# Causal attention plus expert-choice mixture of experts over normalized tokens

A Trainium2 kernel in raw Bass, and a series of changes to it. Each change is traced through the code, then its result is given.

The kernel normalizes the tokens, projects queries, keys, values and router scores, and lets each expert pick a quarter of the tokens by a bitwise threshold search. The main loop then runs one attention batch and one expert per step: TensorE forms scores and expert products, ScalarE takes exponentials and tanh, Pool masks `probs` and issues the indirect gathers and scatter-adds, and VectorE empties `misc_ps`. Many small products share the one PSUM tensor `misc_ps`; TensorE raises `misc_full` when a use is filled, VectorE raises `misc_free` when it is emptied, and `USES` fixes the order of these uses so that `use` and `misc_base` can turn a name into a count. Expert results are added into `acc` in DRAM, read back as `sums` at the end and combined into the output. All ordering between engines is by explicit semaphores.

## The inputs

The reference program's inputs, by name, type and shape:

~~~text
L0_attn_x: float32 [8, 256, 128]
L0_attn_W1: float32 [128, 384]
L0_attn_b1: float32 [384]
L0_attn_Wp: float32 [128, 128]
L0_attn_bp: float32 [128]
L0_ffn_wg: float32 [128, 8]
L0_ffn_w1: float32 [8, 128, 256]
L0_ffn_w3: float32 [8, 128, 256]
L0_ffn_w2: float32 [8, 256, 128]
~~~

## The kernel

This version passes the check below. Parts that the changes do not touch are left out, as marked.

~~~python
from contextlib import ExitStack
import concourse.bass as bass
from concourse import mybir
ALU = mybir.AluOpType
ACT = mybir.ActivationFunctionType
F32 = mybir.dt.float32
BF16 = mybir.dt.bfloat16
I32 = mybir.dt.int32
U32 = mybir.dt.uint32
AX_X = mybir.AxisListType.X
P = 128
HEADS = 16
TOP_BIT = 29
CAND_START = 1 << TOP_BIT
def attention_moe_block(nc, x, w_qk, b_qk, w_v, b_v, w_p, b_p, w_gate, w1, w3, w2, out):
    B, S, E = x.shape
    NE, _, HID = w1.shape
    TOKENS = B * S
    TILES = TOKENS // P
    CAP = TOKENS // 4
    SLOT_TILES = CAP // P
    HC = HID // P
    D = E // HEADS
    CHUNK = 512
    CT = CHUNK // P
    CHUNKS = TOKENS // CHUNK
    PARTS = 3
    GROUPS = 6
    KS = GROUPS * D
    KM = KS + PARTS
    ROW = E + NE
    INV_SQRT_D = float(D) ** -0.5
    MASKED = -1.0e6
# ... lines 34 to 36 left out
    with ExitStack() as ctx:
        def sb(name, shape, dt=F32):
            return ctx.enter_context(nc.sbuf_tensor(name, shape, dt))
        def bank(name):
            return ctx.enter_context(nc.psum_tensor(name, [P, 512], F32))
        def sem(name):
            return ctx.enter_context(nc.semaphore(name))
        table = nc.dram_tensor("token_table", (TOKENS, ROW), F32).ap()
        acc = nc.dram_tensor("expert_sum", (TOKENS, E), F32).ap()
        qk_dram = nc.dram_tensor("qk_parts", (2, PARTS, 2, P // 2, TOKENS), BF16).ap()
# ... lines 47 to 184 left out
        counted = sem("counted")
        count_ps = sem("count_ps")
        rejected = sem("rejected")
        next_up = sem("next_up")
        pick = sem("pick")
        gt_eq_up = sem("gt_eq_up")
        taken_up = sem("taken_up")
        rank_e_up = sem("rank_e_up")
        before_up = sem("before_up")
        tok_counted = sem("tok_counted")
        pick_ps = sem("pick_ps")
        slots_ps = sem("slots_ps")
        tok_up = sem("tok_up")
        qk_in = [[sem(f"qk_in{b}{hp}") for hp in range(2)] for b in range(2)]
        v_up = sem("v_up")
        nat_full = sem("nat_full")
        nat_max = sem("nat_max")
        m_step = sem("m_step")
        m_in = sem("m_in")
        tr_full = sem("tr_full")
        exp_up = sem("exp_up")
        probs_up = sem("probs_up")
        pv_quads = sem("pv_quads")
        oT_up = sem("oT_up")
        misc_full = sem("misc_full")
        misc_free = sem("misc_free")
        post_step = sem("post_step")
        idx_up = sem("idx_up")
        gathered = [sem("gathered0"), sem("gathered1")]
        ew_in = [sem("ew_in0"), sem("ew_in1")]
        scaled_up = sem("scaled_up")
        ff_full = sem("ff_full")
        tanh_up = sem("tanh_up")
        silu_up = sem("silu_up")
        hid_up = sem("hid_up")
        scattered = sem("scattered")
        sums_in = [sem(f"sums_in{c}") for c in range(CHUNKS)]
        result_up = sem("result_up")
        stored = sem("stored")
        USES = {
            "first": ("m0", "xgT", "mT", "y"),
            "mid": ("xgT", "o0", "mT", "a0", "pr0", "o1", "a1", "y", "pr1"),
            "last": ("xgT", "o0", "a0", "pr0", "o1", "a1", "y", "pr1"),
            "end": ("o0", "a0", "pr0", "o1", "a1", "pr1"),
        }
        def misc_base(n):
            return len(USES["first"]) + len(USES["mid"]) * (n - 1)
        def use(n, kind, name):
            at = USES[kind].index(name)
            if kind == "first":
                return at
            if kind == "end":
                return misc_base(B - 1) + len(USES["last"]) + at
            return misc_base(n) + at
        block = ctx.enter_context(nc.Block())
        @block.sync
        def _(sp):
            def load_experts(e, par):
                sp.dma_start(w1_sb[:, par, :], w1[e]).then_inc(ew_in[par], 16)
                sp.dma_start(w3_sb[:, par, :], w3[e]).then_inc(ew_in[par], 16)
                sp.dma_start(w2_sb[:, par], w2[e].rearrange("(c p) n -> p c n", p=P)).then_inc(ew_in[par], 16)
            def load_qk(n, par, hp):
                tok = bass.ds(n * S, S)
                row = 64 * hp
                for part, copies in ((0, 3), (1, 2), (2, 1)):
                    q = qk_dram[0, part, hp].rearrange("(d j) t -> d j t", j=8)[:, :, tok]
                    sp.dma_start(q_aug[row:row + copies * D, par],
                                 q.unsqueeze(0).broadcast_to([copies, D, 8, S])).then_inc(qk_in[par][hp], 16)
                    k = qk_dram[1, 0:copies, hp].rearrange("g (d j) t -> g d j t", j=8)[:, :, :, tok]
                    sp.dma_start(k_aug[row:row + copies * D, par], k).then_inc(qk_in[par][hp], 16)
                    row += copies * D
            def load_m(par, uses):
                sp.wait_ge(misc_free, uses + 1)
                for hp in range(2):
                    sp.dma_start(q_aug[64 * hp + KS:64 * hp + KM, par],
                                 mT[24 * hp:24 * hp + 24, :]).then_inc(m_in, 16)
            for c in range(CHUNKS):
                sp.dma_start(x_nat[:, CT * c:CT * c + CT], x_tok[:, CT * c:CT * c + CT]).then_inc(x_in[c], 16)
                if c == 0:
                    sp.dma_start(wqk_sb[:], w_qk).then_inc(w_in, 16)
                    sp.dma_start(bqk_sb[:], b_qk).then_inc(w_in, 16)
                    sp.dma_start(wvg_sb[:, 0:E], w_v).then_inc(w_in, 16)
                    sp.dma_start(wvg_sb[:, E:ROW], w_gate).then_inc(w_in, 16)
                    sp.dma_start(bv_sb[:], b_v.partition_broadcast(P)).then_inc(w_in, 16)
            sp.dma_start(bp_sb[:], b_p.partition_broadcast(P)).then_inc(wp_in, 16)
            sp.dma_start(wp_sb[:], w_p).then_inc(wp_in, 16)
            load_experts(0, 0)
            for c in range(CHUNKS):
                sp.wait_ge(part2_up, c + 1)
                for t in range(2):
                    sp.dma_start(qk_dram[t].rearrange("g hp r t -> (hp r) g t")[:, :, c * CHUNK:(c + 1) * CHUNK],
                                 qk_parts[:, c % 2, t]).then_inc(parts_out[c % 2], 16)
            sp.wait_ge(aug_ready, 1)
            sp.wait_ge(parts_out[0], 32 * (CHUNKS // 2))
            sp.wait_ge(parts_out[1], 32 * (CHUNKS // 2))
            for n in range(2):
                for hp in range(2):
                    load_qk(n, n, hp)
            sp.wait_ge(scores_up, 1)
            sp.dma_start(table.rearrange("(t p) r -> p t r", p=P), xn[:]).then_inc(table_out, 16)
            sp.wait_ge(x_bias_up, 1)
            sp.dma_start(acc.rearrange("(t p) e -> p t e", p=P), x_bias[:]).then_inc(acc_out, 16)
            load_m(0, use(0, "first", "m0"))
            def batch(n, par, is_first=False, load_next=True):
                if not is_first:
                    sp.wait_ge(misc_full, misc_base(n))
                load_experts(n + 1, 1 - par)
                if load_next:
                    sp.wait_ge(tr_full, 12 * n + 6)
                    load_qk(n + 2, par, 0)
                load_m(1 - par, use(n, "first" if is_first else "mid", "mT"))
                if load_next:
                    sp.wait_ge(tr_full, 12 * n + 12)
                    load_qk(n + 2, par, 1)
            batch(0, 0, is_first=True)
            with sp.Fori(0, (B - 2) // 2 - 1) as i:
                batch(2 * i + 1, 1)
                batch(2 * i + 2, 0)
            batch(B - 3, 1)
            batch(B - 2, 0, load_next=False)
            sp.wait_ge(scattered, 16 * SLOT_TILES * NE)
            sp.wait_ge(acc_out, 16)
            for c in range(CHUNKS):
                sp.dma_start(sums[:, CT * c:CT * c + CT],
                             acc.rearrange("(t p) e -> p t e", p=P)[:, CT * c:CT * c + CT]).then_inc(sums_in[c], 16)
            for c in range(CHUNKS):
                sp.wait_ge(result_up, c + 1)
                sp.dma_start(out_tok[:, CT * c:CT * c + CT], result[:, CT * c:CT * c + CT]).then_inc(stored, 16)
            sp.wait_ge(stored, 16 * CHUNKS)
        @block.gpsimd
        def _(pool):
            pool.memset(ones[:], 1.0).then_inc(consts_up, 1)
            pool.memset(ones16[:], 1.0).then_inc(consts_up, 1)
            pool.memset(zero16[:], 0.0).then_inc(consts_up, 1)
            pool.memset(neg_half[:], -0.5).then_inc(consts_up, 1)
            pool.wait_ge(consts_up, 4)
            pool.affine_select(out=ident[:], in_=ones[:], compare_op=ALU.is_equal, fill=0.0, base=0,
                               pattern=[[1, P]], channel_multiplier=-1).then_inc(consts_up, 1)
            pool.affine_select(out=ident16[:], in_=ones[:], compare_op=ALU.is_equal, fill=0.0, base=0,
                               pattern=[[1, P]], channel_multiplier=-1).then_inc(consts_up, 1)
            pool.affine_select(out=exp_of_row[:].rearrange("e (t f) -> e t f", f=NE),
                               in_=ones[0:NE].rearrange("e (t f) -> e t f", f=NE),
                               compare_op=ALU.is_equal, fill=0.0, base=0,
                               pattern=[[0, TILES], [1, NE]], channel_multiplier=-1).then_inc(consts_up, 1)
            for c in range(CHUNKS):
                pool.wait_ge(mv_up, CT * (c + 1))
# ... lines 331 to 335 left out
                if c == 1:
                    pool.affine_select(out=causal16[:], in_=zero16[:], compare_op=ALU.is_ge, fill=MASKED, base=0,
                                       pattern=[[0, 4], [-1, P]], channel_multiplier=1).then_inc(consts_up, 1)
            pool.memset(k_aug[:], -1.0).then_inc(aug_ready, 1)
            pool.memset(v_aug[:], 0.0).then_inc(aug_ready, 1)
            pool.wait_ge(aug_ready, 2)
            pool.memset(v_aug[:, :, :, :, D:D + 1], 1.0).then_inc(aug_ready, 1)
            pool.iota(slot_row[:], pattern=[[1, CAP]], base=0, channel_multiplier=0,
                      allow_small_or_imprecise_dtypes=True).then_inc(consts_up, 1)
            pool.iota(slot_col[:], pattern=[[P, SLOT_TILES]], base=0, channel_multiplier=1,
                      allow_small_or_imprecise_dtypes=True).then_inc(consts_up, 1)
            pool.iota(exponents[:], pattern=[[-1, TOP_BIT + 1]], base=127 + TOP_BIT,
                      channel_multiplier=0).then_inc(consts_up, 1)
            pool.wait_ge(const_sb, 2)
            pool.affine_select(out=prior16[:], in_=same16[:], compare_op=ALU.is_gt, fill=0.0, base=0,
                               pattern=[[1, P]], channel_multiplier=-1).then_inc(pool_ready, 1)
            pool.wait_ge(wp_in, 32)
            for c in range(CHUNKS):
                pool.wait_ge(x_in[c], 16)
            pool.tensor_tensor(x_bias[:], x_nat[:], bp_sb[:].unsqueeze(1).broadcast_to([P, TILES, E]),
                               ALU.add).then_inc(x_bias_up, 1)
            def settle():
                pool.nop(nofuse=True)
            def copy_v(n, par):
                for u in range(2):
                    pool.tensor_copy(v_aug[:, par, u, :, 0:D],
                                     v_nat[:, bass.ds(2 * n + u, 1), :].rearrange("p o (h d) -> p (o h) d", d=D)
                                     ).then_inc(v_up, 1)
            def gather(e, par):
                pool.tensor_copy(idx[:, par, :], tok_index[:, bass.ds(e, 1), :].rearrange("p o s -> p (o s)")
                                 ).then_inc(idx_up, 1)
                pool.wait_ge(idx_up, e + 1)
                settle()
                for s in range(SLOT_TILES):
                    pool.indirect_dma_start(
                        out=xg[:, par, s, :], out_offset=None, in_=table[:, :],
                        in_offset=bass.IndirectOffsetOnAxis(ap=idx[:, par, s:s + 1], axis=0)
                    ).then_inc(gathered[par], 16)
            def scatter(e, par, uses):
                pool.wait_ge(misc_free, uses)
                if not (isinstance(e, int) and e == 0):
                    pool.wait_ge(scattered, 16 * SLOT_TILES * e)
                settle()
                for s in range(SLOT_TILES):
                    pool.indirect_dma_start(
                        out=acc[:, :], out_offset=bass.IndirectOffsetOnAxis(ap=idx[:, par, s:s + 1], axis=0),
                        in_=y_sb[:, par, s, :], in_offset=None, compute_op=ALU.add
                    ).then_inc(scattered, 16)
            pool.wait_ge(vg_up, TILES)
            pool.wait_ge(aug_ready, 3)
            copy_v(0, 0)
            pool.wait_ge(table_out, 16)
            pool.wait_ge(acc_out, 16)
            pool.wait_ge(tok_up, 1)
            gather(0, 0)
            def mask_unit(n, q, j):
                pool.wait_ge(exp_up, 12 * n + 3 * q + j + 1)
                settle()
                v = probs[:, (3 * q + j) % 6, :]
                if j < 2:
                    v, heads = v.rearrange("p (h k) -> p h k", h=2)[:, :, 0:P], 2
                else:
                    v, heads = v.rearrange("p (h k) -> p h k", h=4), 4
                pool.affine_select(out=v, in_=v, compare_op=ALU.is_ge, fill=0.0, base=0,
                                   pattern=[[0, heads], [1, P]], channel_multiplier=-1).then_inc(probs_up, 1)
            def batch(n, par, kind):
                for q in range(4):
                    for j in range(3):
                        mask_unit(n, q, j)
                    if q == 0 and kind != "first":
                        scatter(n - 1, 1 - par, misc_base(n))
                    if q == 2 and kind != "last":
                        if kind != "first":
                            pool.wait_ge(scattered, 16 * SLOT_TILES * n)
                            pool.wait_ge(pv_quads, 4 * n)
                        copy_v(n + 1, 1 - par)
                        gather(n + 1, 1 - par)
            batch(0, 0, "first")
            with pool.Fori(0, (B - 2) // 2) as i:
                batch(2 * i + 1, 1, "mid")
                batch(2 * i + 2, 0, "mid")
            batch(B - 1, 1, "last")
            scatter(NE - 1, 1, use(B - 1, "last", "y") + 1)
        @block.scalar
        def _(act):
            for c in range(CHUNKS):
                act.wait_ge(xT_ps, c + 1)
                act.activation(xnT[:, c * CHUNK:(c + 1) * CHUNK], nat_ps[c % 2][:], ACT.Copy).then_inc(xT_up, 1)
                act.wait_ge(qk_ps, 2 * c + 2)
                if c == 0:
                    act.wait_ge(w_in, 80)
                else:
                    act.wait_ge(part2_up, c)
                act.activation(qk_f[:, 1], tr_ps[1][:], ACT.Identity, bias=bqk_sb[:, 1:2]).then_inc(k_f_up, 1)
# ... lines 430 to 438 left out
            def exp_unit(n, q, j, kind):
                act.wait_ge(tr_full, 12 * n + 3 * q + j + 1)
                if j == 0 and not (kind == "first" and q < 2):
                    act.wait_ge(pv_quads, 4 * n + q - 1)
                act.activation(probs[:, (3 * q + j) % 6, :], tr_ps[(3 * q + j) % 2][:], ACT.Exp).then_inc(exp_up, 1)
            def take_o(n, half, par):
                act.wait_ge(pv_quads, 4 * n + 2 * half + 2)
                act.activation(oT[:, par, 2 * half:2 * half + 2, :], pv_ps[:].rearrange("p (q t) -> p q t", q=2),
                               ACT.Copy).then_inc(oT_up, 1)
            def tanh(e, c, kind):
                act.wait_ge(ff_full, 4 * e + 2 * c + 1)
                if not (kind == "first" and c == 0):
                    act.wait_ge(silu_up, 2 * e + c)
                act.activation(tanh_g[:], ff_ps[0][:], ACT.Tanh, scale=0.5).then_inc(tanh_up, 1)
            def batch(n, par, kind):
                for q in range(4):
                    for j in range(3):
                        exp_unit(n, q, j, kind)
                    if q == 0 and kind != "first":
                        take_o(n - 1, 1, 1 - par)
                    if q == 1:
                        tanh(n, 0, kind)
                    if q == 2:
                        if kind != "first":
                            act.wait_ge(misc_full, misc_base(n))
                        take_o(n, 0, par)
                        tanh(n, 1, kind)
# ... lines 466 to 472 left out
        def _(dve):
            def normalize(c):
                dve.wait_ge(x_in[c], 16)
                tiles = range(CT * c, CT * c + CT)
                for t in tiles:
                    dve.bn_stats(stats[:, t, :], x_nat[:, t, :]).then_inc(stats_up, 1)
                for t in tiles:
                    dve.wait_ge(stats_up, t + 1)
                    dve.bn_aggr(mean_var[:, t, :], stats[:, t, :]).then_inc(mv_up, 1)
                dve.wait_ge(rstd_up, c + 1)
                for t in tiles:
                    dve.tensor_scalar(xn[:, t, 0:E], x_nat[:, t, :], mean_var[:, t, 0:1], rstd[:, t:t + 1],
                                      ALU.subtract, ALU.mult).then_inc(xn_up, 1)
# ... lines 486 to 504 left out
            dve.wait_ge(const_ps, 1)
            dve.tensor_copy(same16[:], misc_ps[:, 0:P]).then_inc(const_sb, 1)
            dve.tensor_copy(sel_exp[:], misc_ps[:, P:P + NE]).then_inc(const_sb, 1)
            for c in range(CHUNKS):
                if c + 1 < CHUNKS:
                    normalize(c + 1)
                split(c)
            dve.wait_ge(consts_up, 11)
            dve.tensor_scalar(bits_f[:].bitcast(I32), exponents[:], 23, None,
                              ALU.logical_shift_left).then_inc(bits_up, 1)
# ... lines 515 to 517 left out
            def spread(a):
                return a[:].unsqueeze(2).broadcast_to([P, TILES, NE])
# ... lines 520 to 531 left out
            dve.wait_ge(scT_ps, 1)
            dve.tensor_copy(scoresT[:], misc_ps[:, 0:P]).then_inc(search, 1)
            dve.wait_ge(search, 1)
            dve.wait_ge(bits_up, 3)
            def try_bit():
                dve.tensor_scalar(cmp[:], scoresT[:], cand[:].bitcast(F32), 0.0, ALU.is_ge, ALU.add,
                                  accum_out=count[:]).then_inc(counted, 1)
            LOOPS = TOP_BIT
# ... lines 540 to 553 left out
            dve.wait_ge(count_ps, LOOPS + 1)
            dve.tensor_scalar(reject[:], misc_ps[:, 0:1], CAP - 0.5, None, ALU.is_lt).then_inc(rejected, 1)
            dve.wait_ge(rejected, LOOPS + 1)
            dve.tensor_tensor(cand[:], cand[:], reject[:], ALU.bitwise_xor).then_inc(search, 1)
            dve.wait_ge(search, LOOPS + 2)
            steps = [0]
            def link(ins):
                steps[0] += 1
                ins.then_inc(pick, 1)
                dve.wait_ge(pick, steps[0])
            limit = cand[:].bitcast(F32)
# ... lines 565 to 608 left out
            def max_unit(n, q, j):
                dve.wait_ge(nat_full, 12 * n + 3 * q + j + 1)
                if j == 0:
                    dst, heads = row_m[:, 0, 4 * q:4 * q + 4], 4
                else:
                    h = 4 * q + 2 * (j - 1)
                    dst, heads = row_m[:, 1, h:h + 2], 2
                dve.tensor_reduce(dst, nat_ps[(3 * q + j) % 2][:].rearrange("p (h k) -> p h k", h=heads),
                                  AX_X, ALU.max).then_inc(nat_max, 1)
            def split_m(n):
                m = row_m[:].rearrange("p u (g j) -> p u g j", g=2)
                rest = m_rest[:].rearrange("p u (g j) -> p u g j", g=2)
                dve.wait_ge(nat_max, 12 * n + 12)
                dve.tensor_copy(m_parts[:, :, :, 0, :], m).then_inc(m_step, 1)
                dve.wait_ge(m_step, 4 * n + 1)
                dve.tensor_tensor(rest, m, m_parts[:, :, :, 0, :], ALU.subtract).then_inc(m_step, 1)
                dve.wait_ge(m_step, 4 * n + 2)
                dve.tensor_copy(m_parts[:, :, :, 1, :], rest).then_inc(m_step, 1)
                dve.wait_ge(m_step, 4 * n + 3)
                dve.tensor_tensor(m_parts[:, :, :, 2, :], rest, m_parts[:, :, :, 1, :],
                                  ALU.subtract).then_inc(m_step, 1)
            def take_mT(n, uses):
                dve.wait_ge(misc_full, uses + 1)
                if not (isinstance(n, int) and n == 0):
                    dve.wait_ge(m_in, 32 * n)
                dve.tensor_copy(mT[:], misc_ps[:].bitcast(BF16)[0:48, 0:S]).then_inc(misc_free, 1)
            for q in range(4):
                for j in range(3):
                    max_unit(0, q, j)
            split_m(0)
            take_mT(0, use(0, "first", "m0"))
            def scale_rows(e, par):
                dve.wait_ge(gathered[par], 8 * SLOT_TILES * (e - par) + 16 * SLOT_TILES)
                dve.tensor_tensor(xg_scaled[:], xg[:, par, :, 0:E],
                                  xg[:, par, :, bass.ds(E + e, 1)].broadcast_to([P, SLOT_TILES, E]),
                                  ALU.mult).then_inc(scaled_up, 1)
            def take_xT(uses):
                dve.wait_ge(misc_full, uses + 1)
                dve.tensor_copy(xgT[:], misc_ps[:]).then_inc(misc_free, 1)
            def take_o(k, uses):
                o = misc_ps[:].rearrange("p (h r) -> p h r", r=32)
                dve.wait_ge(misc_full, uses + 1)
                dve.reciprocal(o_inv[:], o[:, :, D]).then_inc(post_step, 1)
                dve.wait_ge(post_step, k + 1)
                dve.tensor_tensor(o_nat[:], o[:, :, 0:D], o_inv[:].unsqueeze(2).broadcast_to([P, HEADS, D]),
                                  ALU.mult).then_inc(misc_free, 1)
            def take_a(uses):
                dve.wait_ge(misc_full, uses + 1)
                dve.tensor_copy(o_normT[:], misc_ps[:, 0:P]).then_inc(misc_free, 1)
            def take_pr(n, u, uses):
                dve.wait_ge(misc_full, uses + 1)
                dve.tensor_copy(attn[:, bass.ds(2 * n + u, 1), :], misc_ps[:, 0:E].unsqueeze(1)
                                ).then_inc(misc_free, 1)
            def gated(e, c):
                dve.wait_ge(tanh_up, 2 * e + c + 1)
                dve.scalar_tensor_tensor(out=silu2[:], in0=tanh_g[:], scalar=1.0, in1=ff_ps[0][:],
                                         op0=ALU.add, op1=ALU.mult).then_inc(silu_up, 1)
                dve.wait_ge(silu_up, 2 * e + c + 1)
                dve.wait_ge(ff_full, 4 * e + 2 * c + 2)
                dve.scalar_tensor_tensor(out=hid[:, c, :], in0=silu2[:], scalar=0.5, in1=ff_ps[1][:],
                                         op0=ALU.mult, op1=ALU.mult).then_inc(hid_up, 1)
            def take_y(e, par, uses, kind):
                dve.wait_ge(misc_full, uses + 1)
                if kind != "first":
                    if not (isinstance(e, int) and e < 2):
                        dve.wait_ge(scattered, 16 * SLOT_TILES * (e - 1))
                dve.tensor_copy(y_sb[:, par], misc_ps[:].rearrange("p (s n) -> p s n", s=SLOT_TILES)
                                ).then_inc(misc_free, 1)
            def batch(n, par, kind):
                def at(name):
                    return use(n, kind, name)
                scale_rows(n, par)
                for q in range(4):
                    if q < 2 and kind != "last":
                        for r in range(2 * q, 2 * q + 2):
                            for j in range(3):
                                max_unit(n + 1, r, j)
                    if q == 0:
                        take_xT(at("xgT"))
                    if q == 1 and kind != "first":
                        take_o(2 * (n - 1), at("o0"))
                    if q == 2:
                        if kind != "last":
                            split_m(n + 1)
                            take_mT(n + 1, at("mT"))
                        if kind != "first":
                            take_a(at("a0"))
                        gated(n, 0)
                    if q == 3:
                        if kind != "first":
                            take_pr(n - 1, 0, at("pr0"))
                            take_o(2 * (n - 1) + 1, at("o1"))
                        gated(n, 1)
                        if kind != "first":
                            take_a(at("a1"))
                        take_y(n, par, at("y"), kind)
                        if kind != "first":
                            take_pr(n - 1, 1, at("pr1"))
# ... lines 707 to 711 left out
            for u in range(2):
                take_o(2 * (B - 1) + u, use(B - 1, "end", f"o{u}"))
                take_a(use(B - 1, "end", f"a{u}"))
                take_pr(B - 1, u, use(B - 1, "end", f"pr{u}"))
            dve.wait_ge(misc_free, use(B - 1, "end", "pr1") + 1)
            for c in range(CHUNKS):
                dve.wait_ge(sums_in[c], 16)
# ... lines 719 to 721 left out
        def _(pe):
            pe.wait_ge(consts_up, 7)
            pe.matmul(misc_ps[:, 0:P], exp_of_row[:], exp_of_row[:], start=True, stop=True)
            pe.matmul(misc_ps[:, P:P + NE], exp_of_row[:], ident16[0:NE, 0:NE], start=True,
                      stop=True).then_inc(const_ps, 1)
            for c in range(CHUNKS):
# ... lines 728 to 730 left out
                for u in range(CT):
                    ins = pe.transpose(nat_ps[c % 2][:, u * P:(u + 1) * P], xn[:, CT * c + u, 0:E], ident[:])
                ins.then_inc(xT_ps, 1)
                pe.wait_ge(xT_up, c + 1)
                if c == 0:
# ... lines 736 to 743 left out
                for u in range(2):
                    for v in range(2):
                        t = CT * c + 2 * u + v
                        ins = pe.matmul(ff_ps[u][:, v * ROW:(v + 1) * ROW], xnT[:, t * P:(t + 1) * P], wvg_sb[:],
                                        start=True, stop=True)
                    ins.then_inc(vg_ps, 1)
            pe.wait_ge(const_sb, 2)
            pe.wait_ge(scores_up, 1)
            pe.transpose(misc_ps[:, 0:P], scores[:].rearrange("p t e -> p (t e)"), ident[:]).then_inc(scT_ps, 1)
            pe.wait_ge(search, 1)
            with pe.Fori(0, TOP_BIT + 1) as i:
                pe.wait_ge(counted, i + 1)
                pe.matmul(misc_ps[:, 0:1], same16[:], count[:], start=True, stop=True).then_inc(count_ps, 1)
            pe.wait_ge(gt_eq_up, 1)
            pe.wait_ge(pool_ready, 1)
            pe.matmul(misc_ps[:, 0:1], same16[:], gt_eq16[:, 0:1], start=True, stop=True)
            pe.matmul(misc_ps[:, 1:2], prior16[:], gt_eq16[:, 1:2], start=True, stop=True).then_inc(pick_ps, 1)
            pe.wait_ge(taken_up, 1)
            pe.matmul(misc_ps[:, 0:1], prior16[:], taken16[:], start=True, stop=True)
            pe.matmul(misc_ps[:, 1:2], prior16[:], ones16[:], start=True, stop=True).then_inc(pick_ps, 1)
            pe.wait_ge(rank_e_up, 1)
            for s in range(SLOT_TILES):
                ins = pe.matmul(tr_ps[0][:, s * NE * 3:(s + 1) * NE * 3], in_tile[:, s * P:(s + 1) * P],
                                meta_e[:].rearrange("p e m -> p (e m)"), start=True, stop=True)
            ins.then_inc(slots_ps, 1)
            for e in range(NE):
                if e >= 2:
                    pe.wait_ge(before_up, e - 1)
                for s in range(SLOT_TILES):
                    ins = pe.matmul(nat_ps[e % 2][:, s * P:(s + 1) * P], in_tile[:, s * P:(s + 1) * P],
                                    rank_e[:, e, :], start=True, stop=True)
                ins.then_inc(slots_ps, 1)
            def nat_unit(n, par, q, j):
                hp = q // 2
                lo = 64 * hp
                ps = nat_ps[(3 * q + j) % 2]
                if j == 0 and q in (0, 2):
                    pe.wait_ge(qk_in[par][hp], 48 * (n - par) + 96)
                if not (isinstance(n, int) and n == 0 and q == 0 and j < 2):
                    pe.wait_ge(nat_max, 12 * n + 3 * q + j - 1)
# ... lines 784 to 791 left out
                else:
                    pe.matmul(ps[:].rearrange("p (h k) -> p h k", h=2)[:, :, P:S], ident16[:], causal16[:, 0:2, :],
                              start=True, stop=False, skip_group_check=True)
                    for c in range(2):
                        jj = (4 * q + 2 * (j - 1) + c) % 8
                        ins = pe.matmul(ps[:, c * S:(c + 1) * S], q_aug[lo:lo + KS, par, jj, P:S],
                                        k_aug[lo:lo + KS, par, jj, 0:S], start=False, stop=True,
                                        skip_group_check=True)
                ins.then_inc(nat_full, 1)
            def tr_unit(n, par, q, j, kind):
                hp = q // 2
                lo = 64 * hp
                ps = tr_ps[(3 * q + j) % 2]
                if q == 0 and j == 0:
# ... lines 806 to 808 left out
                if j < 2:
                    for c in range(2):
                        jj = (4 * q + 2 * j + c) % 8
                        ins = pe.matmul(ps[:, c * S:(c + 1) * S], k_aug[lo:lo + KM, par, jj, 0:P],
                                        q_aug[lo:lo + KM, par, jj, :], start=True, stop=True)
                else:
                    for c in range(4):
                        jj = (4 * q + c) % 8
                        ins = pe.matmul(ps[:, c * P:(c + 1) * P], k_aug[lo:lo + KM, par, jj, P:S],
                                        q_aug[lo:lo + KM, par, jj, P:S], start=True, stop=True)
                ins.then_inc(tr_full, 1)
            def pv(n, par, q, kind):
                pe.wait_ge(probs_up, 12 * n + 3 * q + 3)
                if q == 0:
                    pe.wait_ge(v_up, 2 * n + 2)
                if q % 2 == 0 and not (kind == "first" and q == 0):
                    pe.wait_ge(oT_up, 2 * n + q // 2)
                col = (q % 2) * S
                for c in range(4):
                    pe.matmul(pv_ps[32 * c:32 * c + 32, col:col + S], v_aug[:, par, 0, 4 * q + c, :],
                              probs[:, (3 * q + c // 2) % 6, (c % 2) * S:(c % 2) * S + S], start=True, stop=False,
                              tile_position=(0, 32 * c), skip_group_check=True)
                for c in range(4):
                    ins = pe.matmul(pv_ps[32 * c:32 * c + 32, col + P:col + S], v_aug[:, par, 1, 4 * q + c, :],
                                    probs[:, (3 * q + 2) % 6, c * P:(c + 1) * P], start=False, stop=True,
                                    tile_position=(0, 32 * c), skip_group_check=True)
                ins.then_inc(pv_quads, 1)
            def misc_wait(uses):
                if not (isinstance(uses, int) and uses == 0):
                    pe.wait_ge(misc_free, uses)
            def turn_m(uses):
                misc_wait(uses)
                pe.nop(nofuse=True)
                for u in range(2):
                    ins = pe.transpose(misc_ps[:].bitcast(BF16)[0:48, u * P:(u + 1) * P],
                                       m_parts[:, u].rearrange("p g s j -> p (g s j)"), ident16[:])
                ins.then_inc(misc_full, 1)
            def turn_rows(e, uses):
                misc_wait(uses)
                pe.wait_ge(scaled_up, e + 1)
                for s in range(SLOT_TILES):
                    ins = pe.transpose(misc_ps[:, s * P:(s + 1) * P], xg_scaled[:, s, :], ident[:])
                ins.then_inc(misc_full, 1)
            def gate_up(e, par, c, uses):
                if c == 0:
                    pe.wait_ge(misc_free, uses + 1)
                    pe.wait_ge(ew_in[par], 24 * (e - par) + 48)
                if not (isinstance(e, int) and e == 0 and c == 0):
                    pe.wait_ge(hid_up, 2 * e + c)
                pe.matmul(ff_ps[0][:], w1_sb[:, par, c * P:(c + 1) * P], xgT[:], start=True, stop=True
                          ).then_inc(ff_full, 1)
                pe.matmul(ff_ps[1][:], w3_sb[:, par, c * P:(c + 1) * P], xgT[:], start=True, stop=True
                          ).then_inc(ff_full, 1)
            def down(e, par, uses):
                misc_wait(uses)
                pe.wait_ge(hid_up, 2 * e + 2)
                for s in range(SLOT_TILES):
                    for c in range(HC):
                        ins = pe.matmul(misc_ps[:, s * P:(s + 1) * P], hid[:, c, s * P:(s + 1) * P],
                                        w2_sb[:, par, c, :], start=(c == 0), stop=(c == HC - 1))
                ins.then_inc(misc_full, 1)
            def turn_o(n, par, u, uses):
                misc_wait(uses)
                pe.wait_ge(oT_up, 2 * n + 2)
                for q in range(4):
                    ins = pe.transpose(misc_ps[:, q * P:(q + 1) * P], oT[:, par, q, u * P:(u + 1) * P], ident[:])
                ins.then_inc(misc_full, 1)
            def turn_a(uses):
                misc_wait(uses)
                pe.transpose(misc_ps[:, 0:P], o_nat[:].rearrange("p h d -> p (h d)"), ident[:]).then_inc(misc_full, 1)
            def project(uses):
                misc_wait(uses)
                pe.matmul(misc_ps[:, 0:E], o_normT[:], wp_sb[:], start=True, stop=True).then_inc(misc_full, 1)
            for q in range(4):
                for j in range(3):
                    if q == 0 and j == 0:
                        pe.wait_ge(tok_up, 1)
                        pe.wait_ge(consts_up, 11)
                        pe.wait_ge(wp_in, 32)
                    nat_unit(0, 0, q, j)
            pe.wait_ge(m_step, 4)
            turn_m(0)
            def batch(n, par, kind):
                def at(name):
                    return use(n, kind, name)
                for q in range(4):
                    for j in range(3):
                        tr_unit(n, par, q, j, kind)
                        if q < 2 and kind != "last":
                            for k in (2 * j, 2 * j + 1):
                                nat_unit(n + 1, 1 - par, 2 * q + k // 3, k % 3)
                    if q > 0:
                        pv(n, par, q - 1, kind)
                    elif kind != "first":
                        pv(n - 1, 1 - par, 3, kind)
                    if q == 0:
                        turn_rows(n, at("xgT"))
                    if q == 1:
                        if kind != "first":
                            turn_o(n - 1, 1 - par, 0, at("o0"))
                        gate_up(n, par, 0, at("xgT"))
                    if q == 2:
                        if kind != "last":
                            pe.wait_ge(m_step, 4 * (n + 1) + 4)
                            turn_m(at("mT"))
                        if kind != "first":
                            turn_a(at("a0"))
                        gate_up(n, par, 1, None)
                    if q == 3:
                        if kind != "first":
                            project(at("pr0"))
                            turn_o(n - 1, 1 - par, 1, at("o1"))
                            turn_a(at("a1"))
                        down(n, par, at("y"))
                        if kind != "first":
                            project(at("pr1"))
# ... lines 925 to 934 left out
def kernel(**inputs):
# ... lines 936 to 940 left out
    E = x.shape[-1]
# ... lines 942 to 958 left out
    args = [nc.dram_tensor(k, v.shape, _mybir.dt.from_np(v.dtype), kind="ExternalInput").ap()
            for k, v in arrays.items()]
    out = nc.dram_tensor("out", x.shape, _mybir.dt.from_np(x.dtype), kind="ExternalOutput").ap()
# ... lines 962 to 965 left out
~~~

## The check

Each version is built for the chip and then run in the instruction-level simulator with its race detector on. The run must end, and the outputs must be finite and agree with the reference within bounds. A version can fail by a data race (a PSUM bank conflict among them), a semaphore race, a deadlock, NaN or inf, wrong values, a read of memory that it has not written, or a refusal by the build. The simulator fills memory that was never written with NaN and refuses most reads of bytes that still belong to an earlier tile.

## Change 1, to the kernel above

~~~diff
--- before.py
+++ after.py
@@ -200,6 +200,7 @@
         nat_full = sem("nat_full")
         nat_max = sem("nat_max")
         m_step = sem("m_step")
+        mT_up = sem("mT_up")
         m_in = sem("m_in")
         tr_full = sem("tr_full")
         exp_up = sem("exp_up")
@@ -253,8 +254,8 @@
                     k = qk_dram[1, 0:copies, hp].rearrange("g (d j) t -> g d j t", j=8)[:, :, :, tok]
                     sp.dma_start(k_aug[row:row + copies * D, par], k).then_inc(qk_in[par][hp], 16)
                     row += copies * D
-            def load_m(par, uses):
-                sp.wait_ge(misc_free, uses + 1)
+            def load_m(n, par):
+                sp.wait_ge(mT_up, n + 1)
                 for hp in range(2):
                     sp.dma_start(q_aug[64 * hp + KS:64 * hp + KM, par],
                                  mT[24 * hp:24 * hp + 24, :]).then_inc(m_in, 16)
@@ -284,7 +285,7 @@
             sp.dma_start(table.rearrange("(t p) r -> p t r", p=P), xn[:]).then_inc(table_out, 16)
             sp.wait_ge(x_bias_up, 1)
             sp.dma_start(acc.rearrange("(t p) e -> p t e", p=P), x_bias[:]).then_inc(acc_out, 16)
-            load_m(0, use(0, "first", "m0"))
+            load_m(0, 0)
             def batch(n, par, is_first=False, load_next=True):
                 if not is_first:
                     sp.wait_ge(misc_full, misc_base(n))
@@ -292,7 +293,7 @@
                 if load_next:
                     sp.wait_ge(tr_full, 12 * n + 6)
                     load_qk(n + 2, par, 0)
-                load_m(1 - par, use(n, "first" if is_first else "mid", "mT"))
+                load_m(n + 1, 1 - par)
                 if load_next:
                     sp.wait_ge(tr_full, 12 * n + 12)
                     load_qk(n + 2, par, 1)
@@ -355,7 +356,7 @@
             pool.tensor_tensor(x_bias[:], x_nat[:], bp_sb[:].unsqueeze(1).broadcast_to([P, TILES, E]),
                                ALU.add).then_inc(x_bias_up, 1)
             def settle():
-                pool.nop(nofuse=True)
+                pool.wait_ge(consts_up, 1)
             def copy_v(n, par):
                 for u in range(2):
                     pool.tensor_copy(v_aug[:, par, u, :, 0:D],
@@ -631,7 +632,8 @@
                 dve.wait_ge(misc_full, uses + 1)
                 if not (isinstance(n, int) and n == 0):
                     dve.wait_ge(m_in, 32 * n)
-                dve.tensor_copy(mT[:], misc_ps[:].bitcast(BF16)[0:48, 0:S]).then_inc(misc_free, 1)
+                ins = dve.tensor_copy(mT[:], misc_ps[:].bitcast(BF16)[0:48, 0:S])
+                ins.then_inc(mT_up, 1)
             for q in range(4):
                 for j in range(3):
                     max_unit(0, q, j)
@@ -838,7 +840,7 @@
                     pe.wait_ge(misc_free, uses)
             def turn_m(uses):
                 misc_wait(uses)
-                pe.nop(nofuse=True)
+                pe.wait_ge(consts_up, 1)
                 for u in range(2):
                     ins = pe.transpose(misc_ps[:].bitcast(BF16)[0:48, u * P:(u + 1) * P],
                                        m_parts[:, u].rearrange("p g s j -> p (g s j)"), ident16[:])
~~~

The change adds semaphore `mT_up`, which `take_mT` increments in place of `misc_free` and `load_m` awaits, and replaces both `nop` calls with waits on `consts_up`. Two things are to be checked: whether instructions following `settle` and the new wait in `turn_m` start only once the preceding waits are met, and whether `misc_free` reaches every count that `use` and `misc_base` derive from `USES`.

`consts_up` has reached 4 on Pool before `settle` is first called, because `pool.wait_ge(consts_up, 4)` stands far above it. TensorE passes `pe.wait_ge(consts_up, 11)` before `turn_m(0)`. The new waits for 1 are met at once, and the `misc_wait`, `m_step`, `idx_up`, `scattered` and `exp_up` waits remain in front of them. That place holds.

`USES["first"]` is `("m0", "xgT", "mT", "y")`, so "xgT" has index 1 and needs one earlier release, that of "m0". `take_mT(0, ...)` supplied it; now it raises `mT_up`, and `misc_free` stays at 0. `turn_m(0)` has brought `misc_full` to 1.

At the end of q = 0 in batch 0, TensorE enters `turn_rows(n, at("xgT"))`, whose `misc_wait` needs `misc_free` at 1. The next release in VectorE's order is in `take_xT`, which first needs `misc_full` at 2. That second count comes from the blocked `turn_rows`, so the circle closes. With three `tr_unit` calls done, ScalarE stops at `tr_full` 4, Pool at `exp_up` 4 and sync at `tr_full` 6: a deadlock.

Verdict: it deadlocks.

Result: the version deadlocked.

~~~text
DeadlockException: Deadlock detected!
simulate(): machine quiescent with 20 timeline(s) still parked — deadlock:
  core 0 I-116: parked on SemWait { wait: SyncWait { sync_type: semaphore, id: 161, ant_name: Some("tr_full"), wait_mode: sem_ge_imm, wait_value: Some(6), wait_reg: None }, receive_overhead_ns: 0 }
  core 0 I-1398: parked on SemWait { wait: SyncWait { sync_type: semaphore, id: 166, ant_name: Some("misc_full"), wait_mode: sem_ge_imm, wait_value: Some(2), wait_reg: None }, receive_overhead_ns: 7 }
  core 0 I-1400: parked on DeviceAcquire { device: Engine { engine: DVE, component: WAIT_STAGE }, role: OTHER, parts: DeviceParts { mask: 65535, mode: 0 } }
  core 0 I-1402: parked on DeviceAcquire { device: Engine { engine: DVE, component: WAIT_STAGE }, role: OTHER, parts: DeviceParts { mask: 65535, mode: 0 } }
[cut]
~~~

## Change 2, to the kernel above

~~~diff
--- before.py
+++ after.py
@@ -375,7 +375,6 @@
                 pool.wait_ge(misc_free, uses)
                 if not (isinstance(e, int) and e == 0):
                     pool.wait_ge(scattered, 16 * SLOT_TILES * e)
-                settle()
                 for s in range(SLOT_TILES):
                     pool.indirect_dma_start(
                         out=acc[:, :], out_offset=bass.IndirectOffsetOnAxis(ap=idx[:, par, s:s + 1], axis=0),
@@ -390,7 +389,6 @@
             gather(0, 0)
             def mask_unit(n, q, j):
                 pool.wait_ge(exp_up, 12 * n + 3 * q + j + 1)
-                settle()
                 v = probs[:, (3 * q + j) % 6, :]
                 if j < 2:
                     v, heads = v.rearrange("p (h k) -> p h k", h=2)[:, :, 0:P], 2
~~~

The change removes the `settle()` call from `scatter` and from `mask_unit`, leaving the one in `gather`. Two things are to be checked: whether each `indirect_dma_start` in `scatter` is issued only after its waits on `misc_free` and `scattered` are met, and whether the `affine_select` in `mask_unit` touches `probs` only after `exp_up` reaches its count.

`scatter` now goes from `pool.wait_ge(misc_free, uses)` and, for later experts, `pool.wait_ge(scattered, 16 * SLOT_TILES * e)` straight into the indirect DMAs. The removed `nop` held no wait and no increment. The page "DMA: Bandwidth & Descriptors" of the Trainium skill states that a semaphore wait happens on the issuing sequencer before dispatch, so both counts are reached before a DMA goes out. `misc_base(1)` is 4 and "y" is the fourth use of the first batch; a mid batch adds 9 with "y" eighth, and the closing call takes `use(B - 1, "last", "y")` plus 1. Each count covers the copy into `y_sb`. The e earlier scatters post `16 * SLOT_TILES` each, so all their additions have landed.

`exp_unit` raises `exp_up` twelve times per batch on ScalarE's strict FIFO queue. The count 12n + 3q + j + 1 is reached only when unit 3q + j of batch n has filled slot `(3 * q + j) % 6`. That wait stands directly in front of `affine_select`, which therefore masks finished exponentials.

Verdict: it passes the check.

Result: the version passed the check.

## Change 3, to the kernel above

~~~diff
--- before.py
+++ after.py
@@ -365,7 +365,6 @@
                 pool.tensor_copy(idx[:, par, :], tok_index[:, bass.ds(e, 1), :].rearrange("p o s -> p (o s)")
                                  ).then_inc(idx_up, 1)
                 pool.wait_ge(idx_up, e + 1)
-                settle()
                 for s in range(SLOT_TILES):
                     pool.indirect_dma_start(
                         out=xg[:, par, s, :], out_offset=None, in_=table[:, :],
~~~

The change removes the `settle()` call that stood in `gather` between the wait on `idx_up` and the indirect DMAs. Two things are to be checked: whether every `indirect_dma_start` there reads `idx` only after the `tensor_copy` into it has completed, and whether the first `gather` reads `table` only after the wait on `table_out` is met.

In `gather` the `tensor_copy` into `idx[:, par, :]` carries `.then_inc(idx_up, 1)`, and `pool.wait_ge(idx_up, e + 1)` follows it. The calls run through e = 0, 1, 2 and so on, each waiting for its own copy, so the count is e when gather e starts and only this copy makes it e + 1. The page "GPSIMD Engine Reference" of the Trainium skill states that an instruction completes when all eight cores are done and the written data has landed in SBUF. The wait of a DMA is served on the issuing sequencer before dispatch, so every `indirect_dma_start` reads a finished `idx`. The removed `nop` raised no semaphore in this chain.

The sync engine stores `xn` into `table` with `.then_inc(table_out, 16)`, and only the full 16 means that every share of the transfer has landed. On Pool, `pool.wait_ge(table_out, 16)` precedes the waits on `acc_out` and `tok_up` and then `gather(0, 0)`. The first gather therefore dispatches its DMAs against a complete `table`, and later gathers come after it in the same program.

Verdict: it passes the check.

Result: the version passed the check.
